# A change to a kernel

A Trainium2 kernel in Tile. Each change is traced through the code before it is run; then its result is given, and at the end why.

## The inputs

From the reference program:

~~~python
kernel_name = 'mk_recurrent_d1_jaxref_r8_f6554f'
_drawn_inputs = setup_inputs
def setup_inputs(seed: int=0):
    np.random.seed(seed)
    _w = jnp.asarray
    def _L0_attn_setup():
        import jax, jax.numpy as jnp
        import numpy as np
        B, L, D = (2, 256, 256)
        H, G, E = (16, 4, 128)
        KV = H // G
        OUT = D
        key = jax.random.key(seed)
        ks = jax.random.split(key, 12)
        s_in = 1.0 / np.sqrt(D)
        s_o = 1.0 / np.sqrt(H * E)
        return {'x': jax.random.normal(ks[0], (B, L, D), jnp.float32), 'Wq': jax.random.normal(ks[1], (D, H * E), jnp.float32) * s_in, 'bq': jnp.zeros((H * E,), jnp.float32), 'Wk': jax.random.normal(ks[2], (D, KV * E), jnp.float32) * s_in, 'bk': jnp.zeros((KV * E,), jnp.float32), 'Wv': jax.random.normal(ks[3], (D, KV * E), jnp.float32) * s_in, 'bv': jnp.zeros((KV * E,), jnp.float32), 'Wo': jax.random.normal(ks[4], (H * E, OUT), jnp.float32) * s_o, 'bo': jnp.zeros((OUT,), jnp.float32), 'gamma': jnp.ones((OUT,), jnp.float32), 'beta': jnp.zeros((OUT,), jnp.float32)}
    _L0_attn_in = _L0_attn_setup()
    def _L0_ffn_setup():
        import jax, jax.numpy as jnp
        import numpy as np
        HIDDEN = 256
        INTER = 1024
        BATCH, LOCAL_SEQ = (2, 512)
        key = jax.random.key(seed)
        k1, k2, k3 = jax.random.split(key, 3)
        h_shard = jax.random.normal(k1, (BATCH, LOCAL_SEQ, HIDDEN), dtype=jnp.float32)
        w_gate_up = jax.random.normal(k2, (2 * INTER, HIDDEN), dtype=jnp.float32) * 0.02
        w_down = jax.random.normal(k3, (HIDDEN, INTER), dtype=jnp.float32) * 0.02
        return {'h_shard': h_shard, 'w_gate_up': w_gate_up, 'w_down': w_down}
    _L0_ffn_in = _L0_ffn_setup()
    _d = {'L0_attn_x': _L0_attn_in['x'], 'L0_attn_Wq': _L0_attn_in['Wq'], 'L0_attn_bq': _L0_attn_in['bq'], 'L0_attn_Wk': _L0_attn_in['Wk'], 'L0_attn_bk': _L0_attn_in['bk'], 'L0_attn_Wv': _L0_attn_in['Wv'], 'L0_attn_bv': _L0_attn_in['bv'], 'L0_attn_Wo': _L0_attn_in['Wo'], 'L0_attn_bo': _L0_attn_in['bo'], 'L0_attn_gamma': _L0_attn_in['gamma'], 'L0_attn_beta': _L0_attn_in['beta'], 'L0_ffn_w_gate_up': _L0_ffn_in['w_gate_up'], 'L0_ffn_w_down': _L0_ffn_in['w_down']}
    _x0 = _d['L0_attn_x']
    _d['L0_attn_x'] = jax.random.normal(jax.random.fold_in(jax.random.key(seed), 1), (4, 512, 256), dtype=_x0.dtype)
    del _x0
    return _d
def setup_inputs(seed=0):
    import zlib
    import numpy as np
    out = dict(_drawn_inputs(seed))
    spreads = {'L0_attn_bq': (0.0, 0.8),
     'L0_attn_bk': (0.0, 0.8),
     'L0_attn_bv': (0.0, 0.8),
     'L0_attn_bo': (0.0, 0.8),
     'L0_attn_gamma': (1.0, 0.6),
     'L0_attn_beta': (0.0, 0.8)}
    factors = {'L0_attn_Wq': 8.0,
     'L0_attn_Wk': 8.0,
     'L0_attn_Wv': 8.0,
     'L0_attn_Wo': 8.0,
     'L0_ffn_w_gate_up': 2.798}
    for name, (base, spread) in spreads.items():
        noise = np.random.default_rng([zlib.crc32(name.encode()), seed]).standard_normal(out[name].shape)
        drawn = base * np.exp(spread * noise) if base else spread * noise
        out[name] = jnp.asarray(drawn.astype(out[name].dtype))
    for name, factor in factors.items():
        out[name] = (out[name] * factor).astype(out[name].dtype)
    return out
~~~

## The kernel

This version passes the check below.

~~~python
import math
from contextlib import ExitStack, contextmanager, nullcontext
import concourse.bass as bass
import concourse.tile as tile
from concourse import mybir
from concourse.bass import ds, ts
from concourse.masks import make_identity
from concourse._compat import with_exitstack
F32 = mybir.dt.float32
F32R = mybir.dt.float32r
AF = mybir.ActivationFunctionType
ALU = mybir.AluOpType
PSUM = bass.MemoryType.PSUM
DRAM = bass.MemoryType.DRAM
P = 128
EPS = 1e-5
MASK = -1e9
HIGHEST = 3.4028235e38
TUNE = {}
@with_exitstack
def kernel_body(
    ctx: ExitStack,
    tc: tile.TileContext,
    x: bass.AP,
    wq: bass.AP,
    bqT: bass.AP,
    wk: bass.AP,
    bkT: bass.AP,
    wv: bass.AP,
    bvT: bass.AP,
    wo: bass.AP,
    bo: bass.AP,
    gamma: bass.AP,
    beta: bass.AP,
    wguT: bass.AP,
    wdT: bass.AP,
    out: bass.AP,
):
    nc = tc.nc
    B, L, D = x.shape
    E = bqT.shape[0]
    H = bqT.shape[1]
    KV = bkT.shape[1]
    G = H // KV
    INTER = wdT.shape[0]
    NT = L // P
    ND = D // P
    NI = INTER // P
    assert E == P and L == 512 and KV * E == 512 and G == 4 and ND == 2
    SCALE = 1.0 / math.sqrt(E)
    const = ctx.enter_context(tc.tile_pool(name="const", bufs=1))
    work = ctx.enter_context(tc.tile_pool(name="work", bufs=2))
    psum = ctx.enter_context(tc.tile_pool(name="psum", bufs=2, space=PSUM))
    dram = ctx.enter_context(tc.tile_pool(name="dram", bufs=1, space=DRAM))
    def pair(tag, bufs, name, n=512):
        return work.tile([P, 2, n], F32R, tag=tag, bufs=bufs, name=name)
    def split_psum(dst, src, bias=None):
        hi, lo = dst[:, 0], dst[:, 1]
        if bias is None:
            first = nc.scalar.copy(hi, src)
            nc.vector.tensor_tensor(lo, src, hi.bitcast(F32), ALU.subtract)
        else:
            first = nc.scalar.activation(hi, src, AF.Identity, bias=bias)
            nc.vector.scalar_tensor_tensor(lo, src, bias, hi.bitcast(F32), ALU.add, ALU.subtract)
        return first
    def product(out_ap, lhs, rhs, first, last, **kw):
        nc.tensor.matmul(out_ap, lhs[0], rhs[0], start=first, stop=False, **kw)
        nc.tensor.matmul(out_ap, lhs[0], rhs[1], start=False, stop=False, **kw)
        nc.tensor.matmul(out_ap, lhs[1], rhs[0], start=False, stop=last, **kw)
    def split_sbuf(dst, src, hi_on, lo_on):
        if hi_on is nc.scalar:
            nc.scalar.copy(dst[0], src)
        else:
            hi_on.tensor_scalar(dst[0], src, 1.0, 1.0, ALU.mult, ALU.mult)
        lo_on.tensor_tensor(dst[1], src, dst[0].bitcast(F32), ALU.subtract)
    def load_w(name, views, hi_on=None, lo_on=None):
        st = work.tile([P, 1024], F32, tag="stage", bufs=2, name=f"st_{name}")
        at = 0
        for v in views:
            n = math.prod(v.shape[1:])
            dst = st[:, ds(at, n)]
            if len(v.shape) == 3:
                dst = dst.rearrange("p (a n) -> p a n", a=v.shape[1])
            nc.sync.dma_start(dst, v)
            at += n
        w = work.tile([P, 2, 1024], F32R, tag="w", bufs=10, name=f"w_{name}")
        n = 512
        for k in range(1024 // n):
            split_sbuf(
                (w[:, 0, ts(k, n)], w[:, 1, ts(k, n)]), st[:, ts(k, n)], hi_on or nc.gpsimd, lo_on or nc.gpsimd
            )
        return w
    def load_x(b, tag):
        t = work.tile([P, NT, D], F32, tag=tag, bufs=2, name=f"x_{b}")
        src = x[b].rearrange("(t p) d -> p t d", p=P)
        if b == 0:
            for i in range(NT):
                (nc.sync, nc.scalar)[i % 2].dma_start(t[:, i], src[:, i])
        else:
            nc.sync.dma_start(t, src)
        return t
    gu_v = wguT.rearrange("(c p) (u f) -> c p u f", p=P, u=2)
    wd_v = wdT.rearrange("(f p) n -> p f n", p=P)
    wq_v = wq.rearrange("(c p) (r g e) -> c g p r e", p=P, r=G, g=KV)
    wo_v = wo.rearrange("(r g e) n -> g e r n", r=G, g=KV)
    def load_first():
        st = work.tile([P, ND, 2, 2, P], F32, tag="stage", bufs=2, name="st_gu0")
        w = work.tile([P, 2, 1024], F32R, tag="w", bufs=10, name="w_gu0")
        wv_ = w.rearrange("p s (c u f n) -> p s c u f n", c=ND, u=2, f=2)
        for f in range(2):
            for c in range(ND):
                (nc.sync, nc.scalar)[c].dma_start(st[:, c, :, f], gu_v[c][:, :, ts(f, P)])
        for f in range(2):
            split_sbuf((wv_[:, 0, :, :, f], wv_[:, 1, :, :, f]), st[:, :, :, f], nc.scalar, nc.gpsimd)
        return w
    xs = {0: load_x(0, "xT")}
    ident = const.tile([P, P], F32, name="ident")
    make_identity(nc, ident)
    mhalf = const.tile([P, NT], F32, name="mhalf")
    nc.gpsimd.memset(mhalf, -0.5)
    warm = const.tile([P, 1], F32, name="warm")
    nc.scalar.activation(warm, mhalf[:, 0:1], AF.Silu)
    mv = const.tile([P, B, NT, 2], F32, name="mv")
    rstd = const.tile([P, B, NT], F32, name="rstd")
    def moments(dst, src, name):
        st = work.tile([P, nc.vector.BN_STATS_DIM], F32, tag="st", bufs=4, name=name)
        nc.vector.bn_stats(st, src)
        nc.vector.bn_aggr(dst, st)
    def inverse_root(dst, var):
        nc.vector.tensor_scalar(dst, var, EPS, 1.0, ALU.add, ALU.mult)
        nc.gpsimd.tensor_tensor(dst, dst, mhalf[:, : dst.shape[1]], ALU.pow)
    def stats(b, t0, t1):
        for t in range(t0, t1):
            moments(mv[:, b, t], xs[b][:, t], f"st_{b}_{t}")
        inverse_root(rstd[:, b, t0:t1], mv[:, b, t0:t1, 1])
    xT_dram = [dram.tile([P, ND, 2, L], F32, tag=f"xT{b}", name=f"xT_dram_{b}") for b in range(B)]
    fin_dram = [dram.tile([P, NT, 3, D], F32, tag=f"fin{b}", name=f"fin_dram_{b}") for b in range(B)]
    def normed(b, t):
        xn = work.tile([P, D], F32, tag="xn", bufs=3, name=f"xn_{b}_{t}")
        nc.vector.tensor_scalar(
            xn, xs[b][:, t], mv[:, b, t, 0:1], rstd[:, b, t : t + 1], ALU.subtract, ALU.mult
        )
        nc.sync.dma_start(fin_dram[b][:, t, 0], xn)
        return xn
    xT = {}
    def transposed(b, t):
        if t == 0:
            xT[b] = [pair("pt", 4, f"xT_{b}_{c}") for c in range(ND)]
        xn = [normed(b, t), normed(b, t + 1)]
        pt = psum.tile([P, ND, 2, P], F32, tag="t", bufs=2, name=f"pxt_{b}_{t}")
        for c in range(ND):
            for k in range(2):
                nc.tensor.transpose(pt[:, c, k], xn[k][:, ts(c, P)], ident)
        for c in range(ND):
            dst = xT[b][c][:, :, ds(t * P, 2 * P)]
            split_psum(dst, pt[:, c].rearrange("p k q -> p (k q)"))
        if t + 2 == NT:
            for c in range(ND):
                nc.sync.dma_start(xT_dram[b][:, c], xT[b][c].bitcast(F32))
    def reload(b):
        xT[b] = [pair("xT", 2, f"xT_{b}_{c}_again") for c in range(ND)]
        for c in range(ND):
            nc.sync.dma_start(xT[b][c].bitcast(F32), xT_dram[b][:, c])
    def x_pair(b, c):
        return xT[b][c][:, 0], xT[b][c][:, 1]
    for t in range(0, NT, 2):
        stats(0, t, t + 2)
        transposed(0, t)
        if t == 0:
            wgu = [load_first()]
    mask = const.tile([P, L], F32, name="mask")
    nc.gpsimd.memset(mask, 0.0)
    nc.gpsimd.affine_select(
        out=mask[:, ds(L - P, P)],
        in_=mask[:, ds(L - P, P)],
        compare_op=ALU.is_ge,
        fill=MASK / SCALE,
        base=0,
        pattern=[[-1, P]],
        channel_multiplier=1,
    )
    for s in range(1, 4):
        wgu.append(
            load_w(
                f"gu{s}",
                [gu_v[c][:, :, ts(s, 256)] for c in range(ND)],
                nc.scalar,
                nc.gpsimd if s == 2 else nc.vector,
            )
        )
    for b in range(1, B):
        xs[b] = load_x(b, ("xT", "xT", "p", "p")[b])
    wd = [load_w(f"d{s}", [wd_v[:, ts(s, 4)]]) for s in range(2)]
    bq_sb = const.tile([P, H], F32, name="bq_sb")
    bk_sb = const.tile([P, KV], F32, name="bk_sb")
    bv_sb = const.tile([P, KV], F32, name="bv_sb")
    bo_sb = const.tile([P, D], F32, name="bo_sb")
    gamma_sb = const.tile([P, D], F32, name="gamma_sb")
    beta_sb = const.tile([P, D], F32, name="beta_sb")
    nc.sync.dma_start(gamma_sb, gamma.partition_broadcast(P))
    nc.sync.dma_start(beta_sb, beta.partition_broadcast(P))
    nc.sync.dma_start(bk_sb, bkT)
    nc.sync.dma_start(bq_sb, bqT)
    nc.sync.dma_start(bv_sb, bvT)
    nc.sync.dma_start(bo_sb, bo.partition_broadcast(P))
    ff_tags = [("s", 2), ("s", 2), ("t", 2), ("t", 2), ("mm", 1), ("c", 1)]
    h_tags = [("q", 6)] * 6 + [("k", 5)] * 2 + [("v", 5)] * 2
    h_last = [("q", 6)] * 2 + [("k", 5)] * 3 + [("v", 5)] * 3
    n_ff, n_h = 0, 0
    latest = {}
    inner = {}
    def gate_up(b, f):
        nonlocal n_ff, n_h
        ps = []
        w = wgu[f // 2]
        for u in range(2):
            tags = ff_tags if b + 1 < B else ff_tags[:4]
            tag, bufs = tags[n_ff % len(tags)]
            n_ff += 1
            ps.append(psum.tile([P, L], F32, tag=tag, bufs=bufs, name=f"pg_{b}_{f}_{u}"))
        parts = 2 if (b, f) == (0, 0) else 1
        n = L // parts
        for m in range(parts):
            for u in range(2):
                for c in range(ND):
                    at = c * 512 + u * 256 + (f % 2) * P
                    hi, lo = x_pair(b, c)
                    product(
                        ps[u][:, ts(m, n)],
                        (w[:, 0, ds(at, P)], w[:, 1, ds(at, P)]),
                        (hi[:, ts(m, n)], lo[:, ts(m, n)]),
                        m == 0 and c == 0,
                        c == ND - 1,
                        skip_group_check=parts > 1,
                    )
        h = work.tile([P, L], F32, tag="ctx", bufs=2, name=f"h_{b}_{f}")
        nc.scalar.activation(h, ps[0], AF.Silu)
        nc.vector.tensor_tensor(h, h, ps[1], ALU.mult)
        tag, bufs = h_tags[n_h % len(h_tags)] if b + 1 < B else h_last[f]
        n_h += 1
        hT = pair(tag, bufs, f"hT_{b}_{f}")
        nc.scalar.copy(hT[:, 0], h)
        nc.vector.tensor_tensor(hT[:, 1], h, hT[:, 0].bitcast(F32), ALU.subtract)
        inner[b, f] = hT
    def down(b, t):
        pd = psum.tile([P, D], F32, tag=f"y{t % 2}", bufs=1, name=f"pd_{b}_{t}")
        for f in range(NI):
            hT = inner[b, f][:, :, ts(t, P)]
            w = wd[f // 4][:, :, ts(f % 4, D)]
            product(pd, (hT[:, 0], hT[:, 1]), (w[:, 0], w[:, 1]), f == 0, f == NI - 1)
        g = work.tile([P, 3, D], F32, tag="gate", bufs=2, name=f"gate_{b}_{t}")
        latest.setdefault("gate", []).append(nc.scalar.activation(g[:, 0], pd, AF.Silu))
        eng = nc.gpsimd if b + 1 < B else nc.vector
        eng.tensor_tensor(g[:, 1], g[:, 0], gamma_sb, ALU.mult)
        eng.tensor_tensor(g[:, 2], g[:, 0], beta_sb, ALU.mult)
        eng.tensor_tensor(g[:, 2], g[:, 2], xs[b][:, t], ALU.add)
        nc.sync.dma_start(fin_dram[b][:, t, 1:], g[:, 1:])
    kT, vv, qT, probs, pT, ctxT = {}, {}, {}, {}, {}, {}
    wqs, wos = {}, {}
    q0, k0 = {}, {}
    banks = ["mm", "c"]
    def free_bank():
        banks.append(banks.pop(0))
        return banks[-1]
    @contextmanager
    def behind(*keys):
        with ExitStack() as stack:
            for k in keys:
                for ins in latest[k]:
                    stack.enter_context(tc.issue_after(ins.ins))
            yield
    def whole(t, tag, bufs, name):
        w = work.tile([P, P], F32, tag=tag, bufs=bufs, name=name)
        nc.gpsimd.tensor_tensor(w, t[:, 0, :P].bitcast(F32), t[:, 1, :P].bitcast(F32), ALU.add)
        return w
    def keys(b, g):
        pk = psum.tile([P, L], F32, tag=free_bank(), bufs=1, name=f"pk_{b}_{g}")
        for c in range(ND):
            at = c * 512 + g * E
            product(pk, (wk_sb[:, 0, ds(at, E)], wk_sb[:, 1, ds(at, E)]), x_pair(b, c), c == 0, c == ND - 1)
        k = pair("k", 5, f"kT_{b}_{g}")
        split_psum(k, pk, bk_sb[:, g : g + 1])
        kT[b, g] = k
        k0[b, g] = whole(k, "k0", 2, f"k0_{b}_{g}")
    def values(b, t):
        pv = psum.tile([P, KV * E], F32, tag=free_bank(), bufs=1, name=f"pv_{b}_{t}")
        for c in range(ND):
            xp = x_pair(b, c)
            product(
                pv,
                (xp[0][:, ts(t, P)], xp[1][:, ts(t, P)]),
                (wv_sb[:, 0, ts(c, 512)], wv_sb[:, 1, ts(c, 512)]),
                c == 0,
                c == ND - 1,
            )
        v = pair("v", 5, f"v_{b}_{t}")
        split_psum(v, pv)
        vv[b, t] = v
    def queries(b, g, r):
        h = r * KV + g
        pq = psum.tile([P, L], F32, tag=free_bank(), bufs=1, name=f"pq_{b}_{h}")
        w = wqs[g]
        for c in range(ND):
            at = c * 512 + r * E
            product(pq, (w[:, 0, ds(at, E)], w[:, 1, ds(at, E)]), x_pair(b, c), c == 0, c == ND - 1)
        q = pair("q", 6, f"qT_{b}_{h}")
        split_psum(q, pq, bq_sb[:, h : h + 1])
        qT[b, g, r] = q
        q0[b, g, r] = whole(q, "q0", 5, f"q0_{b}_{h}")
    pair_p = None
    def scores(b, g, i, r):
        nonlocal pair_p
        n = (i + 1) * P
        k = kT[b, g]
        if r == 0:
            if (b, g, i) == steps[-1]:
                p = pair_p[:, :, 2 * P :]
            elif (b, g, i) == steps[-2]:
                pair_p = work.tile([P, G, 3 * P], F32, tag="p", bufs=2, name="p_last")
                p = pair_p[:, :, : 2 * P]
            else:
                p = work.tile([P, G, n], F32, tag="p", bufs=2, name=f"p_{b}_{g}_{i}")
            least = work.tile([P, G], F32, tag="least", bufs=3, name=f"least_{b}_{g}_{i}")
            total = work.tile([P, G], F32, tag="total", bufs=3, name=f"total_{b}_{g}_{i}")
            probs[b, g, i] = p, least, total
        p, least, total = probs[b, g, i]
        q = qT[b, g, r]
        ps = psum.tile([P, L], F32, tag="s", bufs=2, name=f"ps_{b}_{g}_{i}_{r}")
        if i == 0:
            nc.tensor.matmul(ps[:, :P], q0[b, g, r], k0[b, g], start=True, stop=True)
        else:
            product(
                ps[:, :n],
                (q[:, 0, ts(i, P)], q[:, 1, ts(i, P)]),
                (k[:, 0, :n], k[:, 1, :n]),
                True,
                True,
            )
        pr = p[:, r]
        nc.vector.tensor_tensor_reduce(
            pr,
            ps[:, :n],
            mask[:, ds(L - n, n)],
            scale=-SCALE,
            scalar=HIGHEST,
            op0=ALU.add,
            op1=ALU.min,
            accum_out=least[:, r : r + 1],
        )
        with behind("gate") if (b, g, i) == (0, 0, 0) else nullcontext():
            exp = nc.scalar.activation(
                pr,
                pr,
                AF.Exp,
                bias=least[:, r : r + 1],
                scale=-1.0,
                accum_out=total[:, r : r + 1],
            )
        if r == 0:
            latest["exp"] = []
        latest["exp"].append(exp)
        if (b, g) == (B - 1, KV - 1):
            latest[f"exp{i}"] = latest["exp"]
        latest["dve"] = [nc.vector.reciprocal(total[:, r : r + 1], total[:, r : r + 1])]
        latest["pool"] = [nc.gpsimd.tensor_scalar(pr, pr, total[:, r : r + 1], 1.0, ALU.mult, ALU.mult)]
    def transposed_probs(b, g, i, j):
        p = probs[b, g, i][0]
        pt = psum.tile([P, G, P], F32, tag="t", bufs=2, name=f"pt_{b}_{g}_{i}_{j}")
        for r in range(G):
            nc.tensor.transpose(pt[:, r], p[:, r, ts(j, P)], ident)
        t = pair("pt", 4, f"pT_{b}_{g}_{i}_{j}")
        split_psum(t, pt.rearrange("p r q -> p (r q)"))
        pT[b, g, i, j] = t
    def weighted(b, g, i, j):
        if j == 0:
            tag = "mm" if (b, g, i) == steps[-1] else "c"
            ctxT[b, g, i] = psum.tile([P, G * P], F32, tag=tag, bufs=1, name=f"pc_{b}_{g}_{i}")
        pc = ctxT[b, g, i]
        t = pT.pop((b, g, i, j))
        v = vv[b, j][:, :, ts(g, E)]
        product(pc, (v[:, 0], v[:, 1]), (t[:, 0], t[:, 1]), j == 0, j == i)
        if j == i:
            c = pair("stage" if (b, g, i) == steps[-1] else "ctx", 2, f"ctxT_{b}_{g}_{i}")
            latest["ctx"] = [split_psum(c, pc, bv_sb[:, g : g + 1])]
            ctxT[b, g, i] = c
    acc, ys = {}, {}
    mv2 = const.tile([P, B, NT, 2], F32, name="mv2")
    def projected(b, g, i, r):
        if g == 0 and r == 0 and i % 2 == 0:
            acc[b, i // 2] = psum.tile([P, 2, D], F32, tag=f"y{i // 2}", bufs=1, name=f"py_{b}_{i // 2}")
        py = acc[b, i // 2][:, i % 2]
        c = ctxT[b, g, i]
        product(
            py,
            (c[:, 0, ts(r, P)], c[:, 1, ts(r, P)]),
            (wos[g][:, 0, ts(r, D)], wos[g][:, 1, ts(r, D)]),
            g == 0 and r == 0 and i % 2 == 0,
            g == KV - 1 and r == G - 1,
            skip_group_check=True,
        )
        if g == KV - 1 and r == G - 1:
            if b not in ys:
                ys[b] = work.tile([P, NT, D], F32, tag="stage", bufs=2, name=f"y_{b}")
            nc.vector.tensor_tensor(ys[b][:, i], py, bo_sb, ALU.add)
    def activated(b, tiles):
        t0, t1 = min(tiles), max(tiles) + 1
        nc.scalar.activation(ys[b][:, t0:t1], ys[b][:, t0:t1], AF.Gelu)
    fin = {}
    def load_fin(b, t):
        fin[b, t] = work.tile([P, 3, D], F32, tag="gate", bufs=2, name=f"fin_{b}_{t}")
        nc.sync.dma_start(fin[b, t], fin_dram[b][:, t])
    def finished(b, t, last):
        y = ys[b][:, t]
        f = fin.pop((b, t))
        (nc.vector if last else nc.gpsimd).tensor_tensor(y, y, f[:, 0], ALU.add)
        moments(mv2[:, b, t], y, f"st2_{b}_{t}")
        rs = work.tile([P, 1], F32, tag="rs2", name=f"rs2_{b}_{t}")
        inverse_root(rs, mv2[:, b, t, 1:2])
        nc.vector.scalar_tensor_tensor(y, y, mv2[:, b, t, 0:1], f[:, 1], ALU.subtract, ALU.mult)
        nc.vector.scalar_tensor_tensor(y, y, rs, f[:, 2], ALU.mult, ALU.add)
        nc.sync.dma_start(out[b].rearrange("(t p) d -> t p d", p=P)[t], y)
    for b in range(1, B):
        stats(b, 0, NT)
    wk_sb = load_w("k", [wk.rearrange("(c p) n -> p c n", p=P)])
    wv_sb = load_w("v", [wv.rearrange("(c p) n -> p c n", p=P)])
    def load_group(g, half=None):
        if half != 1:
            wqs[g] = load_w(f"q{g}", [wq_v[c, g] for c in range(ND)])
        if half != 0:
            wos[g] = load_w(f"o{g}", [wo_v[g]])
    load_group(0)
    steps = []
    for b in range(B):
        for g in range(KV):
            order = range(NT)
            if (b, g) == (B - 1, KV - 1):
                order = reversed(order)
            steps += [(b, g, i) for i in order]
    for b in range(B):
        for f in range(NI):
            gate_up(b, f)
            if b > 0 and f < NT:
                down(b - 1, f)
            if b + 1 < B:
                if f in (3, 5):
                    transposed(b + 1, f - 3)
                if b + 2 == B and f == NI - 1:
                    reload(0)
            elif f == 1:
                keys(0, 0)
            elif f < 2:
                pass
            elif f < 6:
                queries(0, 0, f - 2)
            elif f == 6:
                values(0, 0)
            else:
                keys(0, 1)
    for t in range(NT):
        down(B - 1, t)
    for r in range(G):
        scores(0, 0, 0, r)
        if r > 1:
            keys(0, r)
    values(0, 1)
    banks = ["mm"]
    load_group(1)
    def ahead(b, g, n):
        if g == 0 and n + 1 < NT and (b, n) != (0, 0):
            yield values, (b, n + 1)
        if g + 1 < KV:
            yield queries, (b, g + 1, n)
        elif b + 1 < B:
            if n == 0:
                reload(b + 1)
            yield keys, (b + 1, n)
            yield queries, (b + 1, 0, n)
            if n == NT - 1:
                yield values, (b + 1, 0)
    def load_group_behind(g, half):
        with behind("pool"):
            load_group(g, half)
    def finished_behind(b, t):
        with behind("pool", "dve"):
            finished(b, t, False)
    def activated_behind(b, tiles):
        with behind(TUNE.get("gelu_behind", "ctx")):
            activated(b, tiles)
    for s, (b, g, i) in enumerate(steps[:-2]):
        n = s % NT
        chunks = []
        for m, (f, a) in enumerate(ahead(b, g, n)):
            chunks.append((0.01 + 0.3 * m, f, a))
        for r in range(G):
            chunks.append((0.05 + 0.17 * r, scores, steps[s + 1] + (r,)))
            if s + 3 == len(steps):
                chunks.append((0.05 + 0.17 * r + 0.1, scores, steps[s + 2] + (r,)))
        for j in range(i + 1):
            chunks.append((0.2 + 0.4 * j / (i + 1), transposed_probs, (b, g, i, j)))
            chunks.append((0.45 + 0.5 * j / (i + 1), weighted, (b, g, i, j)))
        if s > 0:
            for r in range(G):
                chunks.append((0.1 + 0.12 * r, projected, steps[s - 1] + (r,)))
        if b > 0:
            if (g, n) == TUNE.get("gelu_at", (0, NT - 1)):
                chunks.append((TUNE.get("gelu_pos", 0.0), activated_behind, (b - 1, range(NT))))
                chunks.append((0.6, load_fin, (b - 1, 0)))
            elif g == TUNE.get("fin_g", 1):
                if n + 1 < NT:
                    chunks.append((0.6, load_fin, (b - 1, n + 1)))
                chunks.append((TUNE.get("fin_pos", 0.7), finished_behind, (b - 1, n)))
        if b == 0 and g + 2 < KV and n in (1, 2):
            chunks.append((0.9, load_group_behind, (g + 2, n - 1)))
        for _, f, a in sorted(chunks, key=lambda c: c[0]):
            f(*a)
    before, s1, s0 = steps[-3:]
    for j in range(s1[2] + 1):
        transposed_probs(*s1, j)
    for j in range(s0[2] + 1):
        transposed_probs(*s0, j)
    load_fin(B - 1, steps[-4][2])
    with behind("exp1", "exp0"):
        activated(B - 1, [steps[-4][2]])
    finished(B - 1, steps[-4][2], True)
    for r in range(G):
        projected(*before, r)
        if r == 1:
            for j in range(s1[2] + 1):
                weighted(*s1, j)
    for j in range(s0[2] + 1):
        weighted(*s0, j)
    load_fin(B - 1, before[2])
    activated(B - 1, [before[2]])
    for r in range(G):
        projected(*s1, r)
    finished(B - 1, before[2], True)
    for r in range(G):
        projected(*s0, r)
    for _, _, t in (s1, s0):
        load_fin(B - 1, t)
        activated(B - 1, [t])
        finished(B - 1, t, True)
def kernel(
    L0_attn_x,
    L0_attn_Wq,
    L0_attn_bq,
    L0_attn_Wk,
    L0_attn_bk,
    L0_attn_Wv,
    L0_attn_bv,
    L0_attn_Wo,
    L0_attn_bo,
    L0_attn_gamma,
    L0_attn_beta,
    L0_ffn_w_gate_up,
    L0_ffn_w_down,
):
    import numpy as _np
    import concourse.bacc as _bacc
    from concourse.bass_utils import run_bass_kernel_spmd as _run
    given = {
        "x": L0_attn_x,
        "wq": L0_attn_Wq,
        "bqT": _np.asarray(L0_attn_bq).reshape(-1, P).T,
        "wk": L0_attn_Wk,
        "bkT": _np.asarray(L0_attn_bk).reshape(-1, P).T,
        "wv": L0_attn_Wv,
        "bvT": _np.asarray(L0_attn_bv).reshape(-1, P).T,
        "wo": L0_attn_Wo,
        "bo": L0_attn_bo,
        "gamma": L0_attn_gamma,
        "beta": L0_attn_beta,
        "wguT": _np.asarray(L0_ffn_w_gate_up).T,
        "wdT": _np.asarray(L0_ffn_w_down).T,
    }
    nc = _bacc.Bacc("TRN2", target_bir_lowering=False, num_devices=1, dynamic_dma_scratch_size=1024)
    arrays, args = {}, []
    for name, a in given.items():
        a = _np.ascontiguousarray(a)
        arrays[f"in_{name}_dram"] = a
        args.append(
            nc.dram_tensor(f"in_{name}_dram", a.shape, mybir.dt.from_np(a.dtype), kind="ExternalInput").ap()
        )
    shape = arrays["in_x_dram"].shape
    args.append(nc.dram_tensor("out_0_dram", shape, F32, kind="ExternalOutput").ap())
    with tile.TileContext(nc, schedule_with_timeline_sim=True) as tc:
        kernel_body(tc, *args)
    r = _run(nc, [arrays], core_ids=[0])
    return r.results[0]["out_0_dram"]
~~~

## The check

Each version is built for the chip and then run in the instruction-level simulator with its race detector on. The run must end, and the outputs must be finite and agree with the reference within bounds. A version can fail by a data race, a semaphore race, a deadlock, NaN or inf, wrong values, a read of memory that it has not written, or a refusal by the build. The simulator fills memory that was never written with NaN and refuses most reads of bytes that still belong to an earlier tile. Tile gives a tile its slot at its first write; tiles of one tag take their slots in the order in which the code first writes them, while other ready work may be reordered; a deadlock over slots is found when the kernel is built. The race detector takes semaphore waits and drains, with what follows from them, as order. Queue order serves between TensorE's matmuls and transposes, except in the row-tile case below; on another engine it does not order a compute instruction's write after an earlier compute instruction's read, whatever the distance. It also counts as data races, when nothing orders them, two engines on one PSUM bank and 32-partition quadrant, reads included; two matmuls from different row tiles of one tiling mode into one bank and quadrant; and two Pool instructions in which different Q7 cores both read or both write the same 16 partitions, the cores being counted from each operand's start partition. A wait on an engine's compute instruction covers its earlier compute instructions. Most reads of SBUF or PSUM bytes last written under another tensor's name are refused, padding included.

## Change 1, to the kernel above

~~~diff
--- before.py
+++ after.py
@@ -14,6 +14,7 @@
 DRAM = bass.MemoryType.DRAM
 P = 128
 EPS = 1e-5
+S = 32
 MASK = -1e9
 HIGHEST = 3.4028235e38
 TUNE = {}
@@ -67,6 +68,10 @@
         nc.tensor.matmul(out_ap, lhs[0], rhs[0], start=first, stop=False, **kw)
         nc.tensor.matmul(out_ap, lhs[0], rhs[1], start=False, stop=False, **kw)
         nc.tensor.matmul(out_ap, lhs[1], rhs[0], start=False, stop=last, **kw)
+    mhalf = const.tile([P, NT], F32, name="mhalf")
+    nc.gpsimd.memset(mhalf, -0.5)
+    warm = const.tile([P, 1], F32, name="warm")
+    nc.scalar.activation(warm, mhalf[:, 0:1], AF.Silu)
     def split_sbuf(dst, src, hi_on, lo_on):
         if hi_on is nc.scalar:
             nc.scalar.copy(dst[0], src)
@@ -90,36 +95,38 @@
                 (w[:, 0, ts(k, n)], w[:, 1, ts(k, n)]), st[:, ts(k, n)], hi_on or nc.gpsimd, lo_on or nc.gpsimd
             )
         return w
-    def load_x(b, tag):
-        t = work.tile([P, NT, D], F32, tag=tag, bufs=2, name=f"x_{b}")
-        src = x[b].rearrange("(t p) d -> p t d", p=P)
-        if b == 0:
-            for i in range(NT):
-                (nc.sync, nc.scalar)[i % 2].dma_start(t[:, i], src[:, i])
+    p_tiles = [const.tile([P, NT, L], F32, name=f"p{k}") for k in range(2)]
+    def clear(p, n):
+        for t in range(NT - 1):
+            nc.gpsimd.memset(p[:, t, ds(n - P + (t + 1) * S, P - (t + 1) * S)], 0.0)
+    def load_x(b):
+        if b < 2:
+            t = work.tile([P, NT, D], F32, tag="xT", bufs=2, name=f"x_{b}")
         else:
-            nc.sync.dma_start(t, src)
+            t = p_tiles[0][:, ts(b - 2, 2)].rearrange("p a n -> p (a n)").rearrange("p (t d) -> p t d", d=D)
+        if b > 0:
+            nc.sync.dma_start(t, x[b].rearrange("(t p) d -> p t d", p=P))
         return t
     gu_v = wguT.rearrange("(c p) (u f) -> c p u f", p=P, u=2)
     wd_v = wdT.rearrange("(f p) n -> p f n", p=P)
     wq_v = wq.rearrange("(c p) (r g e) -> c g p r e", p=P, r=G, g=KV)
     wo_v = wo.rearrange("(r g e) n -> g e r n", r=G, g=KV)
-    def load_first():
-        st = work.tile([P, ND, 2, 2, P], F32, tag="stage", bufs=2, name="st_gu0")
-        w = work.tile([P, 2, 1024], F32R, tag="w", bufs=10, name="w_gu0")
-        wv_ = w.rearrange("p s (c u f n) -> p s c u f n", c=ND, u=2, f=2)
-        for f in range(2):
-            for c in range(ND):
-                (nc.sync, nc.scalar)[c].dma_start(st[:, c, :, f], gu_v[c][:, :, ts(f, P)])
-        for f in range(2):
-            split_sbuf((wv_[:, 0, :, :, f], wv_[:, 1, :, :, f]), st[:, :, :, f], nc.scalar, nc.gpsimd)
-        return w
-    xs = {0: load_x(0, "xT")}
+    xs = {0: load_x(0)}
+    st_first = work.tile([P, ND, 2, 2, P], F32, tag="stage", bufs=2, name="st_gu0")
+    def load_first(f):
+        for c in range(ND):
+            nc.sync.dma_start(st_first[:, c, :, f], gu_v[c][:, :, ts(f, P)])
+    for t in range(0, NT, 2):
+        for k in range(2):
+            nc.sync.dma_start(xs[0][:, t + k], x[0, ts(t + k, P)])
+        load_first(t // 2)
+    w_first = work.tile([P, 2, 1024], F32R, tag="w", bufs=10, name="w_gu0")
+    def split_first(f):
+        v = w_first.rearrange("p s (c u f n) -> p s c u f n", c=ND, u=2, f=2)
+        for c in range(ND):
+            split_sbuf((v[:, 0, c, :, f], v[:, 1, c, :, f]), st_first[:, c, :, f], nc.scalar, nc.gpsimd)
     ident = const.tile([P, P], F32, name="ident")
     make_identity(nc, ident)
-    mhalf = const.tile([P, NT], F32, name="mhalf")
-    nc.gpsimd.memset(mhalf, -0.5)
-    warm = const.tile([P, 1], F32, name="warm")
-    nc.scalar.activation(warm, mhalf[:, 0:1], AF.Silu)
     mv = const.tile([P, B, NT, 2], F32, name="mv")
     rstd = const.tile([P, B, NT], F32, name="rstd")
     def moments(dst, src, name):
@@ -136,7 +143,7 @@
     xT_dram = [dram.tile([P, ND, 2, L], F32, tag=f"xT{b}", name=f"xT_dram_{b}") for b in range(B)]
     fin_dram = [dram.tile([P, NT, 3, D], F32, tag=f"fin{b}", name=f"fin_dram_{b}") for b in range(B)]
     def normed(b, t):
-        xn = work.tile([P, D], F32, tag="xn", bufs=3, name=f"xn_{b}_{t}")
+        xn = work.tile([P, D], F32, tag="xn", bufs=2, name=f"xn_{b}_{t}")
         nc.vector.tensor_scalar(
             xn, xs[b][:, t], mv[:, b, t, 0:1], rstd[:, b, t : t + 1], ALU.subtract, ALU.mult
         )
@@ -163,22 +170,26 @@
             nc.sync.dma_start(xT[b][c].bitcast(F32), xT_dram[b][:, c])
     def x_pair(b, c):
         return xT[b][c][:, 0], xT[b][c][:, 1]
-    for t in range(0, NT, 2):
-        stats(0, t, t + 2)
-        transposed(0, t)
-        if t == 0:
-            wgu = [load_first()]
+    stats(0, 0, 1)
+    stats(0, 1, 2)
+    transposed(0, 0)
+    split_first(0)
+    stats(0, 2, 4)
+    transposed(0, 2)
+    split_first(1)
+    wgu = [w_first]
     mask = const.tile([P, L], F32, name="mask")
     nc.gpsimd.memset(mask, 0.0)
-    nc.gpsimd.affine_select(
-        out=mask[:, ds(L - P, P)],
-        in_=mask[:, ds(L - P, P)],
-        compare_op=ALU.is_ge,
-        fill=MASK / SCALE,
-        base=0,
-        pattern=[[-1, P]],
-        channel_multiplier=1,
-    )
+    for r in range(G):
+        nc.gpsimd.affine_select(
+            out=mask[ts(r, S), ds(L - S, S)],
+            in_=mask[ts(r, S), ds(L - S, S)],
+            compare_op=ALU.is_ge,
+            fill=MASK / SCALE,
+            base=0,
+            pattern=[[-1, S]],
+            channel_multiplier=1,
+        )
     for s in range(1, 4):
         wgu.append(
             load_w(
@@ -189,14 +200,14 @@
             )
         )
     for b in range(1, B):
-        xs[b] = load_x(b, ("xT", "xT", "p", "p")[b])
+        xs[b] = load_x(b)
     wd = [load_w(f"d{s}", [wd_v[:, ts(s, 4)]]) for s in range(2)]
     bq_sb = const.tile([P, H], F32, name="bq_sb")
     bk_sb = const.tile([P, KV], F32, name="bk_sb")
     bv_sb = const.tile([P, KV], F32, name="bv_sb")
     bo_sb = const.tile([P, D], F32, name="bo_sb")
-    gamma_sb = const.tile([P, D], F32, name="gamma_sb")
-    beta_sb = const.tile([P, D], F32, name="beta_sb")
+    gb_sb = work.tile([P, 2, D], F32, tag="q0", bufs=2, name="gb_sb")
+    gamma_sb, beta_sb = gb_sb[:, 0], gb_sb[:, 1]
     nc.sync.dma_start(gamma_sb, gamma.partition_broadcast(P))
     nc.sync.dma_start(beta_sb, beta.partition_broadcast(P))
     nc.sync.dma_start(bk_sb, bkT)
@@ -204,13 +215,21 @@
     nc.sync.dma_start(bv_sb, bvT)
     nc.sync.dma_start(bo_sb, bo.partition_broadcast(P))
     ff_tags = [("s", 2), ("s", 2), ("t", 2), ("t", 2), ("mm", 1), ("c", 1)]
-    h_tags = [("q", 6)] * 6 + [("k", 5)] * 2 + [("v", 5)] * 2
-    h_last = [("q", 6)] * 2 + [("k", 5)] * 3 + [("v", 5)] * 3
-    n_ff, n_h = 0, 0
+    def h_tiles(b):
+        if b % 2 == 0 or b + 1 == B:
+            for k in range(2 if b % 2 == 0 else 1):
+                t = work.tile([P, G, 2, L], F32R, tag="q", bufs=2, name=f"hq_{b}_{k}")
+                yield from (t[:, r] for r in range(G))
+        else:
+            yield from (pair("k", 4, f"hk_{b}_{k}") for k in range(4))
+        if b % 2:
+            yield from (pair("v", 5, f"hv_{b}_{k}") for k in range(4))
+    n_ff = 0
+    places = None
     latest = {}
     inner = {}
     def gate_up(b, f):
-        nonlocal n_ff, n_h
+        nonlocal n_ff, places
         ps = []
         w = wgu[f // 2]
         for u in range(2):
@@ -236,9 +255,9 @@
         h = work.tile([P, L], F32, tag="ctx", bufs=2, name=f"h_{b}_{f}")
         nc.scalar.activation(h, ps[0], AF.Silu)
         nc.vector.tensor_tensor(h, h, ps[1], ALU.mult)
-        tag, bufs = h_tags[n_h % len(h_tags)] if b + 1 < B else h_last[f]
-        n_h += 1
-        hT = pair(tag, bufs, f"hT_{b}_{f}")
+        if f == 0:
+            places = h_tiles(b)
+        hT = next(places)
         nc.scalar.copy(hT[:, 0], h)
         nc.vector.tensor_tensor(hT[:, 1], h, hT[:, 0].bitcast(F32), ALU.subtract)
         inner[b, f] = hT
@@ -269,19 +288,18 @@
                 for ins in latest[k]:
                     stack.enter_context(tc.issue_after(ins.ins))
             yield
-    def whole(t, tag, bufs, name):
-        w = work.tile([P, P], F32, tag=tag, bufs=bufs, name=name)
-        nc.gpsimd.tensor_tensor(w, t[:, 0, :P].bitcast(F32), t[:, 1, :P].bitcast(F32), ALU.add)
-        return w
+    def whole(dst, t):
+        nc.gpsimd.tensor_tensor(dst, t[:, 0].bitcast(F32), t[:, 1].bitcast(F32), ALU.add)
     def keys(b, g):
         pk = psum.tile([P, L], F32, tag=free_bank(), bufs=1, name=f"pk_{b}_{g}")
         for c in range(ND):
             at = c * 512 + g * E
             product(pk, (wk_sb[:, 0, ds(at, E)], wk_sb[:, 1, ds(at, E)]), x_pair(b, c), c == 0, c == ND - 1)
-        k = pair("k", 5, f"kT_{b}_{g}")
+        k = pair("k", 4, f"kT_{b}_{g}")
         split_psum(k, pk, bk_sb[:, g : g + 1])
         kT[b, g] = k
-        k0[b, g] = whole(k, "k0", 2, f"k0_{b}_{g}")
+        k0[b, g] = work.tile([P, P], F32, tag="k0", bufs=2, name=f"k0_{b}_{g}")
+        whole(k0[b, g], k[:, :, :P])
     def values(b, t):
         pv = psum.tile([P, KV * E], F32, tag=free_bank(), bufs=1, name=f"pv_{b}_{t}")
         for c in range(ND):
@@ -303,44 +321,45 @@
         for c in range(ND):
             at = c * 512 + r * E
             product(pq, (w[:, 0, ds(at, E)], w[:, 1, ds(at, E)]), x_pair(b, c), c == 0, c == ND - 1)
-        q = pair("q", 6, f"qT_{b}_{h}")
-        split_psum(q, pq, bq_sb[:, h : h + 1])
-        qT[b, g, r] = q
-        q0[b, g, r] = whole(q, "q0", 5, f"q0_{b}_{h}")
-    pair_p = None
-    def scores(b, g, i, r):
-        nonlocal pair_p
+        if r == 0:
+            qT[b, g] = work.tile([P, 2, L // S, G, S], F32R, tag="q", bufs=2, name=f"qT_{b}_{g}")
+            q0[b, g] = work.tile([P, NT, G, S], F32, tag="q0", bufs=2, name=f"q0_{b}_{g}")
+        q = qT[b, g][:, :, :, r]
+        split_psum(q, pq.rearrange("p (t n) -> p t n", n=S), bq_sb[:, h : h + 1])
+        whole(q0[b, g][:, :, r], q[:, :, :NT])
+    def scores(b, g, i, t):
         n = (i + 1) * P
+        seen = i * P + (t + 1) * S
         k = kT[b, g]
-        if r == 0:
-            if (b, g, i) == steps[-1]:
-                p = pair_p[:, :, 2 * P :]
-            elif (b, g, i) == steps[-2]:
-                pair_p = work.tile([P, G, 3 * P], F32, tag="p", bufs=2, name="p_last")
-                p = pair_p[:, :, : 2 * P]
+        if t == 0:
+            if (b, g, i) in steps[-3:]:
+                p = work.tile([P, NT, n], F32, tag="w", bufs=10, name=f"p_{b}_{g}_{i}")
+                clear(p, n)
             else:
-                p = work.tile([P, G, n], F32, tag="p", bufs=2, name=f"p_{b}_{g}_{i}")
-            least = work.tile([P, G], F32, tag="least", bufs=3, name=f"least_{b}_{g}_{i}")
-            total = work.tile([P, G], F32, tag="total", bufs=3, name=f"total_{b}_{g}_{i}")
+                p = p_tiles[steps.index((b, g, i)) % 2][:, :, L - n :]
+            least = work.tile([P, NT], F32, tag="least", bufs=3, name=f"least_{b}_{g}_{i}")
+            total = work.tile([P, NT], F32, tag="total", bufs=3, name=f"total_{b}_{g}_{i}")
             probs[b, g, i] = p, least, total
         p, least, total = probs[b, g, i]
-        q = qT[b, g, r]
-        ps = psum.tile([P, L], F32, tag="s", bufs=2, name=f"ps_{b}_{g}_{i}_{r}")
+        r = t
+        ps = psum.tile([P, L], F32, tag="s", bufs=2, name=f"ps_{b}_{g}_{i}_{t}")
         if i == 0:
-            nc.tensor.matmul(ps[:, :P], q0[b, g, r], k0[b, g], start=True, stop=True)
+            q = q0[b, g][:, t].rearrange("p r n -> p (r n)")
+            nc.tensor.matmul(ps[:, :seen], q, k0[b, g][:, :seen], start=True, stop=True)
         else:
+            q = qT[b, g][:, :, i * NT + t].rearrange("p s r n -> p s (r n)")
             product(
-                ps[:, :n],
-                (q[:, 0, ts(i, P)], q[:, 1, ts(i, P)]),
-                (k[:, 0, :n], k[:, 1, :n]),
+                ps[:, :seen],
+                (q[:, 0], q[:, 1]),
+                (k[:, 0, :seen], k[:, 1, :seen]),
                 True,
                 True,
             )
-        pr = p[:, r]
+        pr = p[:, t, :seen]
         nc.vector.tensor_tensor_reduce(
             pr,
-            ps[:, :n],
-            mask[:, ds(L - n, n)],
+            ps[:, :seen],
+            mask[:, L - seen :],
             scale=-SCALE,
             scalar=HIGHEST,
             op0=ALU.add,
@@ -365,11 +384,11 @@
         latest["pool"] = [nc.gpsimd.tensor_scalar(pr, pr, total[:, r : r + 1], 1.0, ALU.mult, ALU.mult)]
     def transposed_probs(b, g, i, j):
         p = probs[b, g, i][0]
-        pt = psum.tile([P, G, P], F32, tag="t", bufs=2, name=f"pt_{b}_{g}_{i}_{j}")
-        for r in range(G):
-            nc.tensor.transpose(pt[:, r], p[:, r, ts(j, P)], ident)
+        pt = psum.tile([P, G, NT, S], F32, tag="t", bufs=2, name=f"pt_{b}_{g}_{i}_{j}")
+        for t in range(NT):
+            nc.tensor.transpose(pt[:, :, t], p[:, t, ts(j, P)], ident)
         t = pair("pt", 4, f"pT_{b}_{g}_{i}_{j}")
-        split_psum(t, pt.rearrange("p r q -> p (r q)"))
+        latest["pT"] = [split_psum(t, pt.rearrange("p r t n -> p (r t n)"))]
         pT[b, g, i, j] = t
     def weighted(b, g, i, j):
         if j == 0:
@@ -386,15 +405,16 @@
     acc, ys = {}, {}
     mv2 = const.tile([P, B, NT, 2], F32, name="mv2")
     def projected(b, g, i, r):
-        if g == 0 and r == 0 and i % 2 == 0:
-            acc[b, i // 2] = psum.tile([P, 2, D], F32, tag=f"y{i // 2}", bufs=1, name=f"py_{b}_{i // 2}")
-        py = acc[b, i // 2][:, i % 2]
+        first = g == 0 and r == 0 and i < 2
+        if first:
+            acc[b, i] = psum.tile([P, 2, D], F32, tag=f"y{i}", bufs=1, name=f"py_{b}_{i}")
+        py = acc[b, i % 2][:, i // 2]
         c = ctxT[b, g, i]
         product(
             py,
             (c[:, 0, ts(r, P)], c[:, 1, ts(r, P)]),
             (wos[g][:, 0, ts(r, D)], wos[g][:, 1, ts(r, D)]),
-            g == 0 and r == 0 and i % 2 == 0,
+            first,
             g == KV - 1 and r == G - 1,
             skip_group_check=True,
         )
@@ -406,8 +426,8 @@
         t0, t1 = min(tiles), max(tiles) + 1
         nc.scalar.activation(ys[b][:, t0:t1], ys[b][:, t0:t1], AF.Gelu)
     fin = {}
-    def load_fin(b, t):
-        fin[b, t] = work.tile([P, 3, D], F32, tag="gate", bufs=2, name=f"fin_{b}_{t}")
+    def load_fin(b, t, tag="gate"):
+        fin[b, t] = work.tile([P, 3, D], F32, tag=tag, bufs=2, name=f"fin_{b}_{t}")
         nc.sync.dma_start(fin[b, t], fin_dram[b][:, t])
     def finished(b, t, last):
         y = ys[b][:, t]
@@ -458,6 +478,8 @@
                 keys(0, 1)
     for t in range(NT):
         down(B - 1, t)
+    for p in p_tiles:
+        clear(p, L)
     for r in range(G):
         scores(0, 0, 0, r)
         if r > 1:
@@ -490,17 +512,17 @@
         n = s % NT
         chunks = []
         for m, (f, a) in enumerate(ahead(b, g, n)):
-            chunks.append((0.01 + 0.3 * m, f, a))
+            pos = TUNE.get("a0", 0.01) + TUNE.get("a1", 0.3) * m
+            chunks.append((min(pos, -1.0) if f is queries and n == NT - 1 else pos, f, a))
         for r in range(G):
-            chunks.append((0.05 + 0.17 * r, scores, steps[s + 1] + (r,)))
-            if s + 3 == len(steps):
-                chunks.append((0.05 + 0.17 * r + 0.1, scores, steps[s + 2] + (r,)))
+            for m in range(1, 4 if s + 4 == len(steps) else 2 if s + 4 < len(steps) else 0):
+                chunks.append((TUNE.get("s0", 0.05) + TUNE.get("s1", 0.17) * r + 0.1 * (m - 1), scores, steps[s + m] + (r,)))
         for j in range(i + 1):
-            chunks.append((0.2 + 0.4 * j / (i + 1), transposed_probs, (b, g, i, j)))
-            chunks.append((0.45 + 0.5 * j / (i + 1), weighted, (b, g, i, j)))
+            chunks.append((TUNE.get("t0", 0.2) + TUNE.get("t1", 0.4) * j / (i + 1), transposed_probs, (b, g, i, j)))
+            chunks.append((TUNE.get("w0", 0.45) + TUNE.get("w1", 0.5) * j / (i + 1), weighted, (b, g, i, j)))
         if s > 0:
             for r in range(G):
-                chunks.append((0.1 + 0.12 * r, projected, steps[s - 1] + (r,)))
+                chunks.append((TUNE.get("o0", 0.1) + TUNE.get("o1", 0.12) * r, projected, steps[s - 1] + (r,)))
         if b > 0:
             if (g, n) == TUNE.get("gelu_at", (0, NT - 1)):
                 chunks.append((TUNE.get("gelu_pos", 0.0), activated_behind, (b - 1, range(NT))))
@@ -513,15 +535,16 @@
             chunks.append((0.9, load_group_behind, (g + 2, n - 1)))
         for _, f, a in sorted(chunks, key=lambda c: c[0]):
             f(*a)
-    before, s1, s0 = steps[-3:]
+    third, before, s1, s0 = steps[-4:]
+    for m, st in enumerate((third, before, s1, s0)):
+        load_fin(B - 1, st[2], ("gate", "xT")[m // 2])
     for j in range(s1[2] + 1):
         transposed_probs(*s1, j)
     for j in range(s0[2] + 1):
         transposed_probs(*s0, j)
-    load_fin(B - 1, steps[-4][2])
     with behind("exp1", "exp0"):
-        activated(B - 1, [steps[-4][2]])
-    finished(B - 1, steps[-4][2], True)
+        activated(B - 1, [third[2]])
+    finished(B - 1, third[2], False)
     for r in range(G):
         projected(*before, r)
         if r == 1:
@@ -529,15 +552,13 @@
                 weighted(*s1, j)
     for j in range(s0[2] + 1):
         weighted(*s0, j)
-    load_fin(B - 1, before[2])
     activated(B - 1, [before[2]])
     for r in range(G):
         projected(*s1, r)
-    finished(B - 1, before[2], True)
+    finished(B - 1, before[2], False)
     for r in range(G):
         projected(*s0, r)
     for _, _, t in (s1, s0):
-        load_fin(B - 1, t)
         activated(B - 1, [t])
         finished(B - 1, t, True)
 def kernel(
~~~

### Trace

1. Hunks in order.
- `S = 32`; `mhalf` and `warm` move up.
- `load_x`: tag "p" is replaced by const `p_tiles` (2 x [128,4,512]); x_2 and x_3 live in `p_tiles[0]`; `clear` zeroes row tails.
- `load_first` and `split_first`: the first weight load is interleaved with x_0.
- `xn` 3 to 2 buffers; `stats(0,0,1)`, `stats(0,1,2)`.
- Mask: four `affine_select`s on 32-partition blocks.
- `gb_sb` in tag "q0"; `h_tiles` replaces the h tag lists ("q" 2 x 16 KiB, "k" 4, "v" 5).
- `keys`/`queries`/`scores`/`transposed_probs`: a score tile is 32 queries x 4 heads.
- `projected`: bank y{i%2}, half i//2.
- Tail: `load_fin` early, two in tag "xT"; p of the last three steps in tag "w"; chunk positions.

2. SBUF bytes per partition. In KiB: w 80, stage 8, xT 8, pt 16, q 32, k 16, v 20, ctx 8, gate 6, xn 2, q0 4, k0 1, total 201. Const: p_tiles 16, mask 2, bo 1, ident 0.5. That is 220.5 KiB = 225,792 bytes. Small tiles padded to 32 bytes (st, least, total, rs2, mhalf, warm, mv, rstd, mv2, biases) add about 900, giving about 226,700. The Trainium skill gives 224 KiB active, 229,376 bytes; less the 1,024 bytes of `dynamic_dma_scratch_size`, 228,352 remain. It fits by about 1.6 KiB.

3. Query layout. `qT` is [P,2,16,G,S]. `q = qT[b, g][:, :, :, r]` is [P,2,16,32], and `pq.rearrange("p (t n) -> p t n", n=S)` matches each half. In `scores`, block i*4+t gives columns (r n), so score partition r*32+n is head r, query i*128+t*32+n. For i=3, t=3, `seen` = 512; for i=0, t=0 it is 32. `q0` receives blocks 0..3 through `q[:, :, :NT]`, each half of shape [P,4,32], equal to its destination.

4. Mask. `mask[:, L - seen :]` puts the last 32 mask columns on the 32 newest keys. Each block r carries the triangle "row n, column m, keep n >= m", with the pattern restarted at each operand (`base=0`). Earlier columns are 0. This is causal if the channel index counts from the operand's start, as cores do in the check; the printed lines do not settle that index.

5. Are the partition-32 Pool instructions a race with the memset? `nc.gpsimd.memset(mask, 0.0)` writes partitions 32-47 on core 2; the r=1 select reads and writes them on core 0. The Trainium skill says consecutive Pool instructions are no barrier between cores and calls for a semaphore wait. The select reads bytes the memset wrote, a tracked dependency on one tile, and the kernel leaves every semaphore to Tile. Among the four selects the partitions are disjoint (0-31, 32-63, ...). A following Pool instruction, such as the gu2 split, touches partitions 32-47 on core 2 but different bytes. The check counts overlap of partitions on different cores, and that pair shares no bytes and so has no data edge. This remains a residual risk.

6. Unwritten bytes of p. Row t writes columns up to i*128+(t+1)*32. In a view `p_tiles[..][:, :, L - n :]` that ends at absolute column 384+(t+1)*32 for every i. `clear(p, L)` zeroes exactly from there to 512 for t=0..2; row 3 needs none. Columns before it are rewritten each step. For the last three, `clear(p, n)` zeroes from n-128+(t+1)*32. `transposed_probs` therefore finds every byte written under its own name.

7. Does `clear` overwrite x_2 or x_3 too early? Their last readers are `down(2,t)` and `down(3,t)`, both before `for p in p_tiles: clear(p, L)` in code, on the same tile, so the memset is tracked after those reads. The views 0:2 and 2:4 do not overlap.

8. Transposes. `pt[:, :, t]` is [P,4,32] and takes 128 columns (r n) of query block t; flattened it is r*128+t*32+n, which `ts(r, P)` in `projected` expects. The output is fp32, so the skill's pairing rule for 1- and 2-byte transposes is not involved. Every element of `pt` is written by t=0..3.

9. Slots of "q", 2. b=0 takes both with hq_0_0 and hq_0_1; b=1 uses k 4 and v 4; b=2 takes both again. hq_3_0 is first written in `gate_up(3,0)`, before `down(2,0)` in code, yet needs `down(2,3)` finished. Is that a cycle? `down(2,t)` needs inner[2], wd, y0/y1 and gate, none depending on hq_3_0. The stalled h holds "ctx" and banks s/t, which `down` does not use. qT[0,0] then waits for hq_2_1 likewise, holding mm or c, also unused by `down`. Ready work passes them, so the stall ends.

10. Later slots. qT[b,g+1] starts at step (b,g,0); qT[b,g-1] had its last scores one step earlier. At n=3 the queries chunk moves to -1.0, ahead of scores at 0.05 that need all four heads. "k" with 4: keys(1,3) at (0,3,3) needs kT[0,0..3] progressively; kT[0,3]'s last scores were at step (0,3,2). q0: gb_sb and q0[0,0] fill both; q0[0,1] comes after `down(3,3)`, the last reader of gamma and beta. "v": hv_3 takes 4 and v_0_0 the fifth.

11. k0 with 2 slots: k0[0,2] waits for scores(0,0,0,3), later in code but independent of it. No cycle.

12. PSUM y banks. i=0 and i=1 at g=0, r=0 start banks y0 and y1 and clear the whole bank's bits; i=2 and i=3 begin with `first` False on the other half, whose bits are clear, so they overwrite. Order 0,1,2,3 in g=0 holds for every b. The reversed last group only accumulates. Reads of one half against writes of the other share a bank tensor, which Tile serialises.

13. Tail. At s = len-4, m=1..3 issues scores for all three remaining steps; at len-3, none. The three p tiles (at most 6 KiB) take w slots whose holders k, v and q0 have finished. least/total have 3 slots for three live steps. fin tiles of 3 KiB use gate (two) and xT (two), where xT[3]'s last queries were in g=2. `latest["exp1"]` and `["exp0"]` are lists filled before `activated`.

14. Opening. `st_first` is written by its DMAs before `split_first` reads it; `mhalf` is set before `warm`; `stats(0,0,1)` slices `mhalf[:, :1]`. The halves of `w_first` cover f=0 and f=1.

15. Weighing. No certain fault appears. The riskiest new access is the partition-offset `affine_select` after the memset, closed by the tracked dependency on `mask`; next is the hq_3_0 stall, closed by the independence of `down(2,t)`. The forecast is a pass, with a Pool-core race the likeliest alternative.

Verdict before the run: it passes the check (chance of passing: 66 in 100).

### Result

The version passed the check.

## Why change 1 passed

A near version read memory that it had not written, or went out of bounds:

~~~text
RuntimeError: Attempt to read data for sbuf tensor q0_1_0_2821 (id: 257) accessed memory that's potentially conflicting with
  - q0_0_2_2070 (line 326, id: 198)
~~~

From that version to this one:

~~~diff
--- before.py
+++ after.py
@@ -513,5 +513,6 @@
         chunks = []
         for m, (f, a) in enumerate(ahead(b, g, n)):
-            chunks.append((TUNE.get("a0", 0.01) + TUNE.get("a1", 0.3) * m, f, a))
+            pos = TUNE.get("a0", 0.01) + TUNE.get("a1", 0.3) * m
+            chunks.append((min(pos, -1.0) if f is queries and n == NT - 1 else pos, f, a))
         for r in range(G):
             for m in range(1, 4 if s + 4 == len(steps) else 2 if s + 4 < len(steps) else 0):
~~~

A score tile now takes 32 queries of all four heads: `q = q0[b, g][:, t].rearrange("p r n -> p (r n)")`. Even the first `scores` call of a group therefore needs `queries` for r = 0 to 3. Before the change each head had its own `q0` tile, and `scores(..., r)` needed only head r.

The place that could break is the step (0,3,3). There `ahead` yields `keys`, then `queries` for (1,0,3), then `values`, so `queries` has m = 1. In the near version its position is 0.01 + 0.3 = 0.31, while `scores(1,0,0,0)` sits at 0.05. Head 3's quarter of `q0_1_0` was then unwritten when read. Tag "q0" has two slots, filled in the order gb_sb, (0,0), (0,1), (0,2), (0,3), (1,0), so `q0_1_0` takes the slot of `q0_0_2`. That is the pair in the message.

Inside a batch, at n = 3, `queries` is m = 0, position 0.01, already before 0.05. Only batch boundaries broke.

`min(pos, -1.0) if f is queries and n == NT - 1` sorts the last head ahead of every score. The deciding rule is the check's: most reads of SBUF or PSUM bytes last written under another tensor's name are refused, as this one was. The message reports this; the order comes from the code.

The trace in hindsight. The forecast was right. Step 10 decided it: the queries chunk "moves to -1.0, ahead of scores at 0.05 that need all four heads". It did not work out the unprotected position, 0.31, or name the batch boundary, and step 15 ranked two other places as riskier.

Step 10 is false in "had its last scores one step earlier". The scores of (b,g-1,3) are issued during step (b,g-1,2), two steps before (b,g,0), so the slot has more slack than stated.

Step 4 left the channel index of `affine_select` open. The pass settles for the simulator that it suits these operands. The pass also settles the Pool-core doubt of step 5 and the slot stall of step 9 as far as the check goes; a chip run is not run.

To carry over. When per-head tiles are merged into one tile that a consumer reads across all heads, recompute the sorted position of the last head's producer against the first consumer, including at batch boundaries where other work comes before it.
